# A change to a kernel

A Trainium2 kernel in raw Bass. Each change is traced through the code before it is run; then its result is given, and at the end why.

## The inputs

From the reference program:

~~~python
kernel_name = 'mk_early_fusion_embed_d1_tok_img768_r4_87c1d6'
~~~

The reference program's inputs, by name, type and shape:

~~~text
x: float32 [32, 3, 96, 96]
x_txt: int32 [32, 128]
L0_tok_ln1_g: float32 [768]
L0_tok_ln1_b: float32 [768]
L0_tok_W_lin: float32 [768, 192]
L0_tok_b_lin: float32 [192]
L0_tok_ln2_g: float32 [192]
L0_tok_ln2_b: float32 [192]
L0_tok_pos_embedding: float32 [1, 37, 192]
L0_tok_cls_token: float32 [1, 1, 192]
L0_txt_atom_configs: float32 [119, 28]
L0_txt_subshell_embeds: float32 [28, 192]
L0_txt_occupancy_embeds: float32 [28, 192]
L0_attn_w_qkv: float32 [192, 576]
L0_attn_w_out: float32 [192, 192]
L0_ffn_Ws: float32 [192, 8]
L0_ffn_bs: float32 [8]
L0_ffn_W1: float32 [8, 192, 768]
L0_ffn_b1: float32 [8, 768]
L0_ffn_W2: float32 [8, 768, 192]
L0_ffn_b2: float32 [8, 192]
~~~

## The kernel

This version passes the check below. Parts that the changes do not touch are left out, as marked.

~~~python
from contextlib import ExitStack
import math
import numpy as np
import concourse.bass as bass
from concourse import mybir
F32 = mybir.dt.float32
F16 = mybir.dt.float16
U8 = mybir.dt.uint8
BF16 = mybir.dt.bfloat16
I32 = mybir.dt.int32
ALU = mybir.AluOpType
ACT = mybir.ActivationFunctionType
AX = mybir.AxisListType
P = 128
B, C, IMG, PATCH = 32, 3, 96, 16
G = IMG // PATCH
NPATCH = G * G
NIMG = NPATCH + 1
TXT = 128
NAT, NCFG = 119, 28
S = NIMG + TXT
SK = NAT + NIMG
SP = TXT + 64
D = 192
DK = D // 2
H, DH = 12, 16
HG, HJ = 3, 4
E, F = 8, 768
FC = F // P
T = B * S
OB = -(-HG * SK // 32)
CAP = (T + P + 31) // 32 * 32
ROW = 196
C_ID = 195
EN = E + 1
DE = EN + D
H_RSTD, H_PROB, H_ID = DE, DE + 1, DE + 2
# ... lines 38 to 44 left out
QK_SCALE = 8.0
MAX_SCALE = 16.0
W_SCALE = 64.0
XS = 4
# ... lines 49 to 55 left out
IT = 2
# ... lines 57 to 83 left out
def spread(ap, axis, n):
    shape = list(ap.shape)
    shape[axis] = n
    return ap.broadcast_to(shape)
class Turn:
    def __init__(self, c, r=None, n=1):
        self.c, self.r, self.n = c, r, n
    def plus(self, d):
        return Turn(self.c + d, self.r, self.n)
    def lin(self, a, k=0):
        return a * self.c + k if self.r is None else self.r * (a * self.n) + (a * self.c + k)
    def of(self, m):
        return self.c // m if self.r is None else self.r * (self.n // m) + self.c // m
    def slot(self, m):
        return self.c % m
    def exists(self, count):
        return self.r is not None or 0 <= self.c < count
class Event:
    def __init__(self, sem, per=1):
        self.sem, self.per = sem, per
    def wait(self, eng, item, k=None):
        if item.r is None and item.c < 0:
            return
        eng.wait_ge(self.sem, item.lin(self.per, self.per if k is None else k))
def build(nc, x, x_txt, ln1_g, ln1_b, W_lin, b_lin, ln2_g, ln2_b, pos, cls_tok, cfg, sub_e, occ_e,
          w_qkv, w_out, Ws, bs, W1, b1, W2, b2, consts, out):
    ctx = ExitStack()
    with ctx:
# ... lines 112 to 115 left out
        def ev(name, per=1):
            return Event(sem(name), per)
        bank = [ctx.enter_context(nc.psum_tensor(f"bank{i}", [P, 512], F32)) for i in range(8)]
# ... lines 119 to 133 left out
        wo_hi = sb("wo_hi", [P, HG, DE], F16)
# ... lines 135 to 139 left out
        log_scale = sb("log_scale", [P, 1])
# ... lines 141 to 144 left out
        wstage1 = sb("wstage1", [P, F])
        wstage2 = sb("wstage2", [P, 3 * D])
        ximg = [sb(f"ximg{i}", [NIMG, DE]) for i in range(XS)]
        tab = sb("tab", [NAT, DE])
        seen = sb("seen", [NAT, B, 2])
        seen_now = [sb(f"seen_now{i}", [NAT, 2]) for i in range(XS)]
        sel = sb("sel", [P, P], F16)
# ... lines 152 to 156 left out
        hA = [sb(f"hA{i}", [NAT, DE]) for i in range(2)]
        q2 = [sb(f"q2_{i}", [P, HG, SK], F16) for i in range(2)]
        mxa = [sb(f"mxa{i}", [P, HG, P], BF16) for i in range(2)]
        mxb = [sb(f"mxb{i}", [P, HG, P + 64], BF16) for i in range(2)]
        recip = sb("recip", [P, OB])
        hrow = [sb(f"hrow{i}", [P, 2, E + ROW]) for i in range(XS)]
# ... lines 163 to 165 left out
        lg = sb("lg", [P, 2, E])
        lgm = sb("lgm", [P, 2])
        lgd = sb("lgd", [P, 2, E])
        lge = sb("lge", [P, 2, E])
        esum = sb("esum", [P, 2])
# ... lines 171 to 257 left out
        pa = [[sb(f"pa{i}_{j}", [NAT, HG * SK]) for j in range(HJ)] for i in range(2)]
# ... lines 259 to 262 left out
        oT = sb("oT", [P, OB * 32])
        den = sb("den", [P, OB * 32])
        w2_hi = sb("w2_hi", [P, E * FC * D], F16)
        w2_lo = sb("w2_lo", [P, E * FC * D], F16)
        w1_hi = sb("w1_hi", [P, E * 2 * F], F16)
        w1_lo = sb("w1_lo", [P, E * 2 * F], F16)
# ... lines 269 to 277 left out
        queue = sb("queue", [1, NW + 1, RS])
# ... lines 279 to 334 left out
        pool_apart = dve_apart = sp_apart = sem("steps_apart")
        part_in = [sem(f"part_in{i}") for i in range(XS)]
        v_in = [sem(f"v_in{i}") for i in range(XS)]
        txt_out = sem("txt_out")
        wo_step = sem("wo_step")
        w1_in, w2_in = ev("w1_in", 32), ev("w2_in", 16)
        w1_scaled, w2_scaled = ev("w1_scaled", 2), ev("w2_scaled", 2)
        w1_split, w2_split = ev("w1_split"), ev("w2_split")
        v_out = ev("v_out")
        q_st2 = ev("q_st2")
        max_text, max_img = ev("max_text", 4), ev("max_img", IT)
        text_taken, img_taken = ev("text_taken", 4), ev("img_taken", IT)
        max_rows = ev("max_rows")
        sc_a, sc_b = ev("sc_a", 4), ev("sc_b", IT)
        exp_a, exp_b = ev("exp_a", 4), ev("exp_b", IT)
# ... lines 350 to 356 stand in the diff
        tok_hot = ev("tok_hot")
        by_token = ev("by_token")
        row_text = ev("row_text")
        onehot = ev("onehot", 8)
        lg_exp = ev("lg_exp")
        prob = ev("prob", 2)
        ranks = ev("ranks")
        slots = ev("slots", 4)
        id_put = ev("id_put", 2)
# ... lines 366 to 383 left out
        def apart(eng, mark):
            eng.sem_inc(mark, 1)
# ... lines 386 to 427 left out
        def weight_piece(s):
            w = Turn(s.c // 2, s.r, s.n // 2)
            if s.r is None:
                return w, slice(w.c * F, w.c * F + F), slice(w.c * 3 * D, (w.c + 1) * 3 * D)
            return w, bass.ds(w.lin(F), F), bass.ds(w.lin(3 * D), 3 * D)
        block = ctx.enter_context(nc.Block())
        @block.sync
        def _(sp):
# ... lines 436 to 446 left out
            for t in range(2):
                sp.dma_start(bs_all[:, t, :], spread(bs.rearrange("(a e) -> a e", a=1), 0, P)).then_inc(route_w_in, 16)
# ... lines 449 to 452 left out
            def images_out(h):
                sp.wait_ge(img_ready, 2 + h)
                sp.dma_start(himg[h * IH:(h + 1) * IH, 1:NIMG, :].rearrange("i (n w) d -> i n w d", n=G),
# ... lines 456 to 460 left out
                        .then_inc(xp_in[h], 16)
            def load(l):
                s = l.slot(XS)
                src = l.c if l.r is None else l.lin(1)
                if 0 < l.c < HEAD and l.c % PER == 0:
                    tiles_out(sp, 1 + l.c // PER)
                if l.c == HEAD - 1:
# ... lines 468 to 473 stand in the diff
                             pimg[src][:, 2 * HG * NIMG:5 * HG * NIMG].rearrange("p (w n) -> p w n", n=NIMG))\
                    .then_inc(part_in[s], 16)
                sp.dma_start(mv[s][DH + 1:P:32, 0:HG, 0:NAT],
                             maskd[src].broadcast_to([HJ, HG, NAT])).then_inc(part_in[s], 16)
                sp.dma_start(seen_now[s][:], seen[:, l.c, :] if l.r is None else seen[:, bass.ds(l.lin(1), 1), :])\
                    .then_inc(part_in[s], 16)
            def load_values(q):
                s = q.slot(XS)
                src = q.c if q.r is None else q.lin(1)
                by_token.wait(sp, q.plus(-XS))
                vd = V[s][:, 1].rearrange("p (g j) d -> p g (j d)", j=HJ)
                vs = vimg[src][:, 0:H * 32].rearrange("r (g n) -> r g n", g=HG)
                sp.dma_start(vd[0:NIMG, :, 64:P], vs[:, :, 64:P]).then_inc(v_in[s], 16)
                sp.dma_start(vd[64:64 + NIMG, :, 0:64], vs[:, :, 0:64]).then_inc(v_in[s], 16)
                sp.dma_start(ximg[s][:], vimg[src][:, H * 32:VW]).then_inc(v_in[s], 16)
                sp.dma_start(tok[s][:], txtd[src].broadcast_to([NAT, P])).then_inc(v_in[s], 16)
            sp.wait_ge(idx_step, 3)
            sp.dma_start(txtd.rearrange("i a n -> i (a n)"), txt_f[:]).then_inc(txt_out, 16)
            images_out(0)
            sp.wait_ge(counted, 5)
# ... lines 494 to 512 left out
            def load_w1(e):
                w1_split.wait(sp, e.plus(-1))
                for half in range(2):
                    k = e.c // 2 * 3 + (2 if e.slot(2) else half)
                    sp.dma_start(wstage1[64 * half:64 * half + 64, :],
                                 w1_thirds[k if e.r is None else e.r * (e.n // 2 * 3) + k]).then_inc(w1_in.sem, 16)
            def load_w2(e):
                w2_split.wait(sp, e.plus(-1))
                sp.dma_start(wstage2[:].rearrange("p (c d) -> p c d", d=D),
                             w2_pieces[:, bass.ds((e.c if e.r is None else e.lin(1)) * 3, 3), :]).then_inc(w2_in.sem, 16)
            sp.wait_ge(late_ready, 2)
            load_w1(Turn(0))
            def step(l, m, q, a, w, p, n, s):
# ... lines 526 to 529 left out
                if a.exists(B):
                    e, _, _ = weight_piece(a)
# ... lines 532 to 537 left out
            def estep(t, h, y):
                if t.exists(NT):
# ... lines 540 to 545 left out
                    if t.plus(-RS).exists(NT):
                        sp.wait_ge(e_out[t.slot(RS)], t.plus(-RS).of(RS) * 16 + 16)
# ... lines 548 to 553 left out
        def _(pool):
# ... lines 555 to 584 left out
            def y_deviation(h):
# ... lines 586 to 588 left out
                pool.tensor_scalar(vary[:], mvy[:, :, 1], EPS, None, ALU.add).then_inc(y_rstd, 1)
# ... lines 590 to 592 left out
            def y_scale(h, w):
                pool.wait_ge(y_mid, G * h + w + 1)
                pool.tensor_scalar(img[h][:, w, :], yi[h][:, w, :], rstdy[:, w:w + 1], None, ALU.mult).then_inc(y_scaled, 1)
            def y_place(h, ws):
                pool.wait_ge(y_scaled, G * h + ws.stop)
                pool.tensor_tensor(img[h][:, ws, :], img[h][:, ws, :],
                                   posr[:, ws.start * D:ws.stop * D].rearrange("p (w d) -> p w d", d=D),
                                   ALU.add).then_inc(img_ready, 1)
            for i in range(2 * G):
                pool.wait_ge(patch_stats, i + 1)
                pool.tensor_scalar(vari[:, i:i + 1], mvi[:, i:i + 1, 1], EPS, None, ALU.add).then_inc(patch_rstd, 1)
                pool.wait_ge(patch_rstd, 2 * i + 1)
                pool.tensor_tensor(rstdi[:, i:i + 1], vari[:, i:i + 1], halfs[0:PR, 0:1], ALU.pow).then_inc(patch_rstd, 1)
                if i == 3:
                    pool.wait_ge(place_in, 16 * 5)
                    pool.tensor_tensor(posr[:].rearrange("p (w d) -> p w d", d=D),
                                       posr[:].rearrange("p (w d) -> p w d", d=D),
                                       spread(b2_all[0:PR, :].unsqueeze(1), 1, G), ALU.add).then_inc(pos_ready, 1)
                if i == 8:
                    pool.wait_ge(pos_ready, 1)
                if i == 7:
                    pool.wait_ge(b2_round, 2)
                    pool.tensor_tensor(b2low[:], b2r[:], b2x[0:1, :], ALU.subtract).then_inc(b2_split, 1)
# ... lines 616 to 627 left out
            def tile_scales(h):
                c = slice(HALF_TILES * h, HALF_TILES * h + HALF_TILES)
                pool.wait_ge(tile_mean, c.stop)
                pool.tensor_scalar(varp[:, c], mvp[:, c, 1], EPS, None, ALU.add).then_inc(tile_rstd, 1)
                pool.tensor_scalar(negp[:, c], mvp[:, c, 0], -1.0, None, ALU.mult).then_inc(tile_rstd, 1)
# ... lines 633 to 635 left out
                pool.tensor_tensor(shiftp[:, c], negp[:, c], rstdp[:, c], ALU.mult).then_inc(tile_rstd, 1)
                pool.tensor_tensor(stdp[:, c], varp[:, c], rstdp[:, c], ALU.mult).then_inc(tile_rstd, 1)
                pool.wait_ge(tile_rstd, 6 * h + 5)
                pool.tensor_scalar(stdp[:, c], stdp[:, c], 1.0 / W_SCALE, None, ALU.mult).then_inc(tile_rstd, 1)
            def tile_seconds(t):
# ... lines 641 to 647 left out
                else:
                    ni = n // NIMG
                    dk, dq, q = (pt[t % PT][:, 0:ni, w].rearrange("p i g n -> p i (g n)") for w in (2, 1, 3))
                    k = by_image(kh[t % 2][:, 0:HG * n])
                pool.tensor_scalar(dk, k, con[:, K_K2M:K_K2M + 1], con[:, K_K2A:K_K2A + 1], ALU.mult, ALU.add)\
                    .then_inc(tile_k2, 1)
                pool.wait_ge(tile_q1, t + 1)
                pool.tensor_scalar(dq, q, con[:, K_K2M:K_K2M + 1], con[:, K_QM:K_QM + 1], ALU.mult, ALU.add)\
                    .then_inc(tile_qm, 1)
            tile_scales(0)
            tile_seconds(0)
            tile_scales(1)
# ... lines 660 to 665 stand in the diff
                    ln2_rstd.wait(pool, n.plus(-1))
                    apart(pool, pool_apart)
                    pool.tensor_scalar(var2[:], sum2[:], 1.0 / D, EPS, ALU.mult, ALU.add).then_inc(ln2_rstd.sem, 1)
                    ln2_rstd.wait(pool, n, 1)
                    pool.tensor_tensor(hrow[c][:, :, H_RSTD], var2[:], halfs[:, 0:2], ALU.pow).then_inc(ln2_rstd.sem, 1)
                if p.exists(B):
                    v = p.slot(2)
                    pool.wait_ge(v_in[p.slot(XS)], p.of(XS) * 64 + 64)
                    by_token.wait(pool, p.plus(-2))
# ... lines 675 to 688 stand in the diff
                    apart(pool, pool_apart)
                    pool.tensor_copy(hrow[c][:, :, H_ID].bitcast(I32), ids[:]).then_inc(id_put.sem, 1)
                    pool.tensor_scalar(ids[:], ids[:], float(S), None, ALU.add).then_inc(id_put.sem, 1)
                    id_put.wait(pool, s)
                    slots.wait(pool, s)
                    prob.wait(pool, s)
                    ln2_rstd.wait(pool, s)
                    row_text.wait(pool, s)
                    apart(pool, pool_apart)
                    pool.indirect_dma_start(routed, bass.IndirectOffsetOnAxis(slot_i[d][:, 0:1], 0),
                                            hrow[c][:, 0, E:], None).then_inc(scattered[c], 16)
                    pool.indirect_dma_start(routed, bass.IndirectOffsetOnAxis(slot_i[d][0:NIMG, 1:2], 0),
                                            hrow[c][0:NIMG, 1, E:], None).then_inc(scattered[c], 16)
                if w.exists(B):
                    o_hi.wait(pool, w)
                    pool.tensor_tensor(otl[:], ot[:], oth[:], ALU.subtract).then_inc(o_lo.sem, 1)
# ... lines 705 to 717 left out
        def _(act):
# ... lines 719 to 721 left out
            act.dma_start(bl_all[:], spread(b_lin.rearrange("(a d) -> a d", a=1), 0, P)).then_inc(patch_w_in, 16)
# ... lines 723 to 726 left out
            for t, src in ((g2_all, ln2_g), (b2_all, ln2_b)):
                act.dma_start(t[:], spread(src.rearrange("(a d) -> a d", a=1), 0, P)).then_inc(place_in, 16)
            act.dma_start(posr[:], spread(pos[0, 1:NIMG, :].rearrange("(a n w) d -> a n (w d)", a=1, n=G), 0, IH))\
                .then_inc(place_in, 16)
            act.dma_start(clsr[:], spread(cls_tok[0], 0, B)).then_inc(place_in, 16)
            act.dma_start(posc[:], spread(pos[0, 0:1, :], 0, B)).then_inc(place_in, 16)
            for i in range(2 * G):
# ... lines 734 to 736 left out
                for c in range(2):
                    last = act.activation(xTi[i % 2][:, 3 * c:3 * c + 3, :],
                                          bank[2 * (i % 2) + c][:, 0:3 * PR].rearrange("p (c n) -> p c n", c=3),
                                          ACT.Copy)
                last.then_inc(act_patchT, 1)
                if 5 <= i < 7:
                    act.wait_ge(wo_step, 2 * (i - 5) + 1)
                    act.activation(wstage1[0:DK, (i - 5) * HG * P:(i - 4) * HG * P], bank[7][0:DK, 0:HG * P], ACT.Copy)\
                        .then_inc(wo_step, 1)
                if i == 4:
                    act.wait_ge(route_w_in, 80)
                    act.wait_ge(pool_zeroed, 2)
                    act.activation(b2x[0:1, :], b2r[:], ACT.Copy, scale=W_SCALE).then_inc(b2_round, 1)
                if i == 5:
                    act.wait_ge(b2_round, 1)
                    act.activation(b2r[:], b2r[:], ACT.Copy, scale=W_SCALE).then_inc(b2_round, 1)
# ... lines 753 to 766 stand in the diff
                act.wait_ge(tile_rstd, 6 + 6 * (t // HALF_TILES))
                if t >= 2:
                    act.wait_ge(tile_T, t - 1)
                act.activation(xnp[t % 2][0:n, :], x[0:n, :], ACT.Identity, bias=shiftp[0:n, t:t + 1],
                               scale=rstdp[0:n, t:t + 1]).then_inc(tile_norm, 1)
            def tile_round(t):
                n = tile_rows(t)
# ... lines 774 to 776 left out
                act.activation(xh[t % 2][:, :, 0:n], bank[t % 2][0:DK, 0:2 * n].rearrange("p (k n) -> p k n", k=2),
                               ACT.Copy).then_inc(tile_hi, 1)
            def tile_firsts(t):
# ... lines 780 to 784 left out
                act.activation(kh[t % 2][:, 0:HG * n], bank[2 + 2 * (t % 2)][:, 0:HG * n], ACT.Copy).then_inc(tile_kh, 1)
# ... lines 786 to 789 left out
                if t == 0:
                    act.activation(tabm[:, 1], src.rearrange("p (g n) -> p g n", n=n), ACT.Copy).then_inc(tile_q1, 1)
                else:
                    act.activation(pt[t % PT][:, 0:n // NIMG, 3].rearrange("p i g n -> p i (g n)"), by_image(src),
                                   ACT.Copy).then_inc(tile_q1, 1)
# ... lines 795 to 797 left out
                if t == 0:
                    act.activation(tab[:, 0:E], src[0:n, D:D + E], ACT.Copy, scale=stdp[0:n, t:t + 1])
                    act.activation(tab[:, E:EN], negp[0:n, t:t + 1], ACT.Copy)
                    act.activation(vtab[0:n, :, 0:DH], v, ACT.Copy, scale=1.0 / QK_SCALE).then_inc(tile_v, 1)
                else:
                    act.activation(vt[t % PT][0:n, H * 32:H * 32 + E], src[0:n, D:D + E], ACT.Copy, scale=stdp[0:n, t:t + 1])
                    act.activation(vt[t % PT][0:n, H * 32 + E:], negp[0:n, t:t + 1], ACT.Copy)
                    act.activation(vt[t % PT][0:n, 0:H * 32].rearrange("p (h d) -> p h d", d=32)[:, :, 0:DH], v, ACT.Copy,
                                   scale=1.0 / QK_SCALE).then_inc(tile_v, 1)
# ... lines 807 to 812 left out
                    tile_round(t)
                if t >= 1:
                    tile_firsts(t - 1)
            def step(l, m, q, a, w, p, n, s):
                if a.exists(B):
                    exps(a, 0)
# ... lines 819 to 832 stand in the diff
                    loaded, stage, hi, cols, scaled = ((w1_in, wstage1, w1_hi, d1, w1_scaled),
# ... lines 834 to 868 stand in the diff
            def estep(t, h, y):
                if t.exists(NT):
                    e_T.wait(act, t)
                    e_h.wait(act, t.plus(-2))
                    act.activation(xeh[t.slot(2)][:], bank[0][:, 0:2 * P].rearrange("p (k n) -> p k n", k=2),
                                   ACT.Copy).then_inc(e_hi.sem, 1)
                if h.exists(NT):
# ... lines 876 to 878 left out
                    for c in range(2):
                        e_h.wait(act, h, c + 1)
                        for m in range(3):
                            fc = 3 * c + m
                            last = act.activation(hf[s][:, fc, :], bank[2 + 2 * s + c][:, m * P:(m + 1) * P], ACT.Gelu,
                                                  bias=b1T[:, bass.ds(ex * FC + fc, 1)], scale=1.0 / W_SCALE)
# ... lines 885 to 887 left out
                    act.activation(hh[s][:, 3:, :], hf[s][:, 3:, :], ACT.Copy).then_inc(e_hh2.sem, 1)
# ... lines 889 to 891 left out
        def _(dve):
# ... lines 893 to 921 left out
            def normalize_patches(i):
# ... lines 923 to 927 left out
                dve.tensor_scalar(xni[i % 2][:].rearrange("p c (r q) -> p c r q", q=PATCH),
                                  xi[h][:].rearrange("p c (r w) -> p c r w", r=PATCH)[:, :, :, w * PATCH:(w + 1) * PATCH]
                                  .rearrange("p c (f r) q -> p (c f) r q", f=2),
                                  mvi[:, i, 0:1], rstdi[:, i:i + 1], ALU.subtract, ALU.mult).then_inc(patch_norm, 1)
            def y_out(i):
                dve.wait_ge(pe_patchY, i + 1)
                dve.tensor_tensor(yi[i // G][:, i % G, :], bank[4 + i % 2][0:PR, 0:D], bias_all[0:PR, :],
                                  ALU.add).then_inc(patch_y, 1)
# ... lines 936 to 949 left out
            def y_middle(h, w):
                dve.scalar_tensor_tensor(out=yi[h][:, w, :], in0=yi[h][:, w, :], scalar=mvy[:, w, 0:1],
                                         in1=g2_all[0:PR, :], op0=ALU.subtract, op1=ALU.mult).then_inc(y_mid, 1)
# ... lines 953 to 970 left out
            for i in range(2 * G):
# ... lines 972 to 1021 left out
                if 2 <= i < 6:
                    q = slice((i - 2) * B // 4, (i - 1) * B // 4)
                    dve.wait_ge(txt_ready, 1)
                    dve.tensor_tensor(same[:, q, :], spread(con[:, K_IOTA:K_IOTA + NAT].unsqueeze(1), 1, B // 4),
                                      spread(txtT[:, q].unsqueeze(2), 2, NAT), ALU.is_equal).then_inc(same_ready, 1)
                if i == 8:
# ... lines 1028 to 1031 left out
                    dve.tensor_scalar(seen[:, :, 1], seen[:, :, 0], 0.0, ABSENT, ALU.is_equal, ALU.mult).then_inc(counted, 1)
# ... lines 1033 to 1056 left out
            def tile_rest(t):
# ... lines 1058 to 1061 left out
                dve.tensor_tensor(xl[t % 2][:, :, 0:n], bank[t % 2][0:DK, 0:2 * n].rearrange("p (k n) -> p k n", k=2),
                                  xh[t % 2][:, :, 0:n], ALU.subtract).then_inc(tile_lo, 1)
            def tile_stacks(t):
# ... lines 1065 to 1076 left out
                dve.scalar_tensor_tensor(out=d1, in0=k, scalar=con[:, K_KLO:K_KLO + 1], in1=ps_k, op0=ALU.mult,
                                         op1=ALU.add).then_inc(tile_k1, 1)
                dve.wait_ge(tile_q1, t + 1)
                dve.tensor_tensor(dl, ps_q, q, ALU.subtract).then_inc(tile_ql, 1)
# ... lines 1081 to 1098 left out
            dve.memset(bank[6][:, HG * SK:OB * 32], 1.0).then_inc(banks_ready, 1)
            def take_max_img(f, u):
                if u == 0:
                    max_rows.wait(dve, f.plus(-2))
                max_img.wait(dve, f, u + 1)
                dve.tensor_reduce(mxb[f.slot(2)][:, :, 64 + 32 * (1 - u) + DH],
                                  bank[0][:, 0:HG * SK].rearrange("p (g n) -> p g n", g=HG),
                                  AX.X, ALU.max).then_inc(img_taken.sem, 1)
            def take_max_text(f, turn):
                j = (turn + 2) % HJ
                max_text.wait(dve, f, turn + 1)
                dve.tensor_reduce(mxa[f.slot(2)][0:NAT, :, 32 * j + DH],
                                  bank[7][0:NAT, 0:HG * SK].rearrange("p (g n) -> p g n", g=HG),
                                  AX.X, ALU.max).then_inc(text_taken.sem, 1)
# ... lines 1113 to 1209 stand in the diff
            dve.tensor_copy(pad_i[:], count[0:1, :]).then_inc(pads_i, 1)
            chain = [0]
            def link(ins):
                chain[0] += 1
                ins.then_inc(list_step, 1)
                dve.wait_ge(list_step, chain[0])
            link(dve.tensor_tensor(cnt_f[:], count[0:1, :], con[0:1, K_BASE:K_BASE + E], ALU.subtract))
            link(dve.tensor_scalar(cnt_i[:], cnt_f[:], float(P - 1), None, ALU.add))
            link(dve.tensor_scalar(cnt_i[:], cnt_i[:], P.bit_length() - 1, None, ALU.logical_shift_right))
            link(dve.tensor_copy(ntile[:], cnt_i[:]))
            link(dve.tensor_scalar(skip[:], ntile[:], -float(P), float(CAP), ALU.mult, ALU.add))
# ... lines 1221 to 1242 left out
            def normalize(n):
                s = n.slot(RS)
                dve.wait_ge(r_in[s], n.of(RS) * 32 + 32)
                e_T.wait(dve, n.plus(-2))
                dve.tensor_scalar(xe[n.slot(2)][:], R[s][:, R_X:R_X + 2 * P], R[s][:, 0:1],
                                  R[s][:, R_RSTD:R_RSTD + 1], ALU.add, ALU.mult).then_inc(e_norm.sem, 1)
            def estep(t, h, y):
                if t.exists(NT):
# ... lines 1251 to 1253 left out
                    dve.tensor_tensor(xeh[t.slot(2)][64:P, 1, :], bank[0][64:P, P:2 * P], xeh[t.slot(2)][64:P, 1, :],
                                      ALU.subtract).then_inc(e_lo.sem, 1)
                if t.plus(1).exists(NT):
                    normalize(t.plus(1))
                if h.exists(NT):
                    s = h.slot(2)
                    for c in range(2):
# ... lines 1261 to 1268 left out
                        dve.tensor_tensor(hl[s][:, m, :], hf[s][:, m, :], hh[s][:, m, :], ALU.subtract).then_inc(e_hl.sem, 1)
                if y.exists(NT):
# ... lines 1271 to 1273 left out
                    if o.exists(NT):
                        dve.wait_ge(e_out[o.slot(RS)], o.of(RS) * 16 + 16)
                    dve.scalar_tensor_tensor(out=res[y.slot(3)][:], in0=bank[6 + y.slot(2)][:, 0:D],
                                             scalar=R[s][:, R_PROB:R_PROB + 1], in1=R[s][:, R_X:R_X + D],
                                             op0=ALU.mult, op1=ALU.add).then_inc(e_res.sem, 1)
# ... lines 1279 to 1281 left out
        def _(pe):
# ... lines 1283 to 1413 left out
            def scores_text(a, k, h, j):
                rows, keys = slice(32 * j, 32 * j + 32), halves[h]
# ... lines 1416 to 1419 left out
            def scores_img(a, k, h, u):
                s, g, j = a.slot(XS), k // 2, 2 - 2 * h + 1 - u
                rows, r = slice(32 * j, 32 * j + 32), 64 * h
# ... lines 1423 to 1425 left out
            def max_scores_text(m, g, h, j):
                rows, queries = slice(32 * j, 32 * j + 32), halves[h]
                return pe.matmul(bank[7][queries, g * SK:(g + 1) * SK], qmT[rows, g, queries],
                                 mv[m.slot(XS)][rows, KM + g, :], start=True, stop=True)
            def max_scores_img(m, g, h, u):
                s, j = m.slot(XS), 2 - 2 * h + 1 - u
                rows, r = slice(32 * j, 32 * j + 32), 64 * h
                return pe.matmul(bank[0][r:r + NIMG, g * SK:(g + 1) * SK], st[s][rows, QM, g, :], mv[s][rows, KM + g, :],
                                 start=True, stop=True)
            def scores(a, m, turn):
                attends, rates = a.exists(B), m.exists(B)
                if attends:
# ... lines 1438 to 1455 stand in the diff
                            last_text = scores_text(a, k, h, turn)
                        if turn < IT:
                            for h in range(2):
                                last_img = scores_img(a, k, h, turn)
                            if k == 2 * HG - 1:
                                last_img.then_inc(sc_b.sem, 1)
                        if k == 2 * HG - 1:
                            last_text.then_inc(sc_a.sem, 1)
                    if rates:
                        if k < HG:
                            for h in range(2):
                                last = max_scores_text(m, k, h, (turn + 2) % HJ)
                            if k == HG - 1:
                                last.then_inc(max_text.sem, 1)
                            if turn < IT:
                                for h in range(2):
                                    last = max_scores_img(m, k, h, turn)
                                if k == HG - 1:
                                    last.then_inc(max_img.sem, 1)
            def weigh(a):
                s = a.slot(XS)
                v_out.wait(pe, a)
                pe.wait_ge(v_in[s], a.of(XS) * 64 + 64)
                o_norm.wait(pe, a.plus(-1))
                exp_a.wait(pe, a)
                exp_b.wait(pe, a)
                for g in range(HG):
                    for j in range(HJ):
                        last = pe.matmul(bank[6][32 * j:32 * j + 32, g * SK:(g + 1) * SK], V[s][0:NAT, 0, HJ * g + j, :],
                                         pa[a.slot(2)][j][0:NAT, g * SK:(g + 1) * SK], start=True, stop=False)
                    for j in range(HJ):
                        last = pe.matmul(bank[6][32 * j:32 * j + 32, g * SK:(g + 1) * SK], V[s][:, 1, HJ * g + j, :],
# ... lines 1488 to 1513 stand in the diff
                    pe.matmul(bank[1][:, o + E:o + 2 * E], ones[:], ohb[:, 0, :], start=False, stop=True)
# ... lines 1515 to 1551 stand in the diff
            w1_split.wait(pe, Turn(B // 2 - 1))
            w2_split.wait(pe, Turn(B // 2 - 1))
            pe.wait_ge(words_ready, 1)
            slots.wait(pe, Turn(B - 1))
            o_norm.wait(pe, Turn(B - 1))
            expert_of = expert_reader(pe)
            AHEAD = 2
            def expert_slices(weights, ex, size, parts, stationary):
                for i in range(0, len(parts), AHEAD):
                    group = [[w[:].bitcast(U8)[:, bass.ds(ex * (size * 2) + c0 * 2, n * 2)].bitcast(F16) for w in weights]
                             for c0, n in parts[i:i + AHEAD]]
# ... lines 1563 to 1628 left out
~~~

## The check

Each version is built for the chip and then run in the instruction-level simulator with its race detector on. The run must end, and the outputs must be finite and agree with the reference within bounds. A version can fail by a data race, a semaphore race, a deadlock, NaN or inf, wrong values, a read of memory that it has not written, or a refusal by the build. The simulator fills memory that was never written with NaN and refuses most reads of bytes that still belong to an earlier tile. The race detector takes semaphore waits and drains, with what follows from them, as order. Queue order serves between TensorE's matmuls and transposes, except in the row-tile case below; on another engine it does not order a compute instruction's write after an earlier compute instruction's read, whatever the distance. It also counts as data races, when nothing orders them, two engines on one PSUM bank and 32-partition quadrant, reads included; two matmuls from different row tiles of one tiling mode into one bank and quadrant; and two Pool instructions in which different Q7 cores both read or both write the same 16 partitions, the cores being counted from each operand's start partition. A wait on an engine's compute instruction covers its earlier compute instructions. Most reads of SBUF or PSUM bytes last written under another tensor's name are refused, padding included.

## Change 1, to the kernel above

~~~diff
--- before.py
+++ after.py
@@ -350,7 +350,7 @@
         pv = ev("pv")
         o_norm = ev("o_norm", 4)
         o_hi, o_lo = ev("o_hi"), ev("o_lo")
-        o_proj = ev("o_proj")
+        o_proj = ev("o_proj", 2)
         h_sum = ev("h_sum", 2)
         ln2_stats = ev("ln2_stats", 2)
         ln2_rstd = ev("ln2_rstd", 2)
@@ -468,6 +468,7 @@
                     for t in range(TILES - PT, TILES):
                         tiles_out(sp, t)
                 exp_a.wait(sp, l.plus(-XS))
+                v_out.wait(sp, l.plus(-XS))
                 sp.dma_start(st[s][:].rearrange("p w g n -> p (w g n)"), pimg[src][:, 0:3 * HG * NIMG])\
                     .then_inc(part_in[s], 16)
                 sp.dma_start(mv[s][:, :, NAT:SK],
@@ -660,6 +661,14 @@
             for t in range(1, TILES):
                 tile_seconds(t)
             def step(l, m, q, a, w, p, n, s):
+                if a.exists(B) and a.slot(2) == 1:
+                    e, cols, _ = weight_piece(a)
+                    w1_scaled.wait(pool, e)
+                    pool.tensor_tensor(w1_lo[:, cols], wstage1[:], w1_hi[:, cols], ALU.subtract).then_inc(w1_split.sem, 1)
+                if w.exists(B) and w.slot(2) == 1:
+                    e, _, cols = weight_piece(w)
+                    w2_scaled.wait(pool, e)
+                    pool.tensor_tensor(w2_lo[:, cols], wstage2[:], w2_hi[:, cols], ALU.subtract).then_inc(w2_split.sem, 1)
                 if n.exists(B):
                     c = n.slot(XS)
                     ln2_stats.wait(pool, n)
@@ -675,14 +684,6 @@
                     apart(pool, pool_apart)
                     pool.tensor_scalar(hot[v][:], tok[p.slot(XS)][:], con[0:NAT, K_PART:K_PART + 1], None, ALU.is_equal)\
                         .then_inc(tok_hot.sem, 1)
-                if a.exists(B) and a.slot(2) == 1:
-                    e, cols, _ = weight_piece(a)
-                    w1_scaled.wait(pool, e)
-                    pool.tensor_tensor(w1_lo[:, cols], wstage1[:], w1_hi[:, cols], ALU.subtract).then_inc(w1_split.sem, 1)
-                if w.exists(B) and w.slot(2) == 1:
-                    e, _, cols = weight_piece(w)
-                    w2_scaled.wait(pool, e)
-                    pool.tensor_tensor(w2_lo[:, cols], wstage2[:], w2_hi[:, cols], ALU.subtract).then_inc(w2_split.sem, 1)
                 if s.exists(B):
                     c, d = s.slot(XS), s.slot(2)
                     id_put.wait(pool, s.plus(-1))
@@ -753,14 +754,14 @@
             def exps(a, j):
                 if j == 0:
                     pv.wait(act, a.plus(-2))
+                sc_a.wait(act, a, j + 1)
+                gone = seen_now[a.slot(XS)][:, 1:2]
+                act.activation(pa[a.slot(2)][j][:], bank[4][0:NAT, 0:HG * SK], ACT.Exp,
+                               scale=float(D) ** -0.5 / QK_SCALE ** 2, bias=gone).then_inc(exp_a.sem, 1)
                 if j < IT:
                     sc_b.wait(act, a, j + 1)
                     act.activation(pb[a.slot(2)][j][:], bank[5][:, 0:HG * SK], ACT.Exp,
                                    scale=float(D) ** -0.5 / QK_SCALE ** 2).then_inc(exp_b.sem, 1)
-                sc_a.wait(act, a, j + 1)
-                gone = seen_now[a.slot(XS)][:, 1:2]
-                act.activation(pa[a.slot(2)][j][:], bank[4][0:NAT, 0:HG * SK], ACT.Exp,
-                               scale=float(D) ** -0.5 / QK_SCALE ** 2, bias=gone).then_inc(exp_a.sem, 1)
             def tile_normal(t):
                 n = tile_rows(t)
                 x = tab[:, EN:DE] if t == 0 else xp[t - 1]
@@ -819,14 +820,14 @@
                 if n.exists(B):
                     c = n.slot(XS)
                     ln2_rstd.wait(act, n.plus(-1), 1)
+                    row_text.wait(act, n)
                     h_sum.wait(act, n)
-                    row_text.wait(act, n)
                     for t in (1, 0):
                         act.activation(square[:, t, :], hrow[c][:, t, EN:DE], ACT.Square, bias=hrow[c][:, t, E:EN],
                                        accum_out=sum2[:, t:t + 1]).then_inc(ln2_stats.sem, 1)
                 if a.exists(B):
                     exps(a, 1)
-                    if a.r is None and a.c == 0:
+                    if a.c == 0:
                         act.wait_ge(himg_out[1], 16)
                         act.wait_ge(b2_low_in, 16)
                     e, d1, d2 = weight_piece(a)
@@ -834,35 +835,34 @@
                                                        (w2_in, wstage2, w2_hi, d2, w2_scaled))[a.slot(2)]
                     loaded.wait(act, e)
                     act.activation(hi[:, cols], stage[:], ACT.Copy, scale=W_SCALE).then_inc(scaled.sem, 1)
+                if q.exists(B):
+                    sc_a.wait(act, q.plus(-2))
+                    max_rows.wait(act, q)
+                    act.activation(q2[q.slot(2)][:].rearrange("p g n -> p (g n)"), bank[2][:, 0:HG * SK], ACT.Copy)\
+                        .then_inc(q_st2.sem, 1)
+                if a.exists(B):
+                    exps(a, 2)
+                    scaled.wait(act, e, 1)
+                    act.activation(stage[:], stage[:], ACT.Copy, scale=W_SCALE).then_inc(scaled.sem, 1)
+                    exps(a, 3)
                     pv.wait(act, a.plus(-XS))
                     times = seen_now[a.slot(XS)][:, 0:1]
                     act.activation(V[a.slot(XS)][0:NAT, 0, :, 0:DH + 1], vtab[:, :, 0:DH + 1], ACT.Copy, scale=times)\
                         .then_inc(v_out.sem, 1)
-                    exps(a, 2)
-                if q.exists(B):
-                    max_rows.wait(act, q)
-                    sc_a.wait(act, q.plus(-2))
-                    act.activation(q2[q.slot(2)][:].rearrange("p g n -> p (g n)"), bank[2][:, 0:HG * SK], ACT.Copy)\
-                        .then_inc(q_st2.sem, 1)
+                if n.exists(B):
+                    prob.wait(act, n.plus(-1), 1)
+                    onehot.wait(act, n, 4)
+                    act.activation(lge[:], lgd[:], ACT.Exp, bias=log_scale[:, 0:1]).then_inc(lg_exp.sem, 1)
                 if w.exists(B):
+                    o_proj.wait(act, w.plus(-1))
                     o_norm.wait(act, w)
-                    o_proj.wait(act, w.plus(-1))
                     act.activation(oth[:], ot[:], ACT.Copy).then_inc(o_hi.sem, 1)
-                if a.exists(B):
-                    exps(a, 3)
-                if n.exists(B):
-                    onehot.wait(act, n, 4)
-                    prob.wait(act, n.plus(-1), 1)
-                    act.activation(lge[:], lgd[:], ACT.Exp, bias=log_scale[:, 0:1]).then_inc(lg_exp.sem, 1)
                 if p.exists(B):
                     c = p.slot(XS)
-                    by_token.wait(act, p)
                     if p.plus(-XS).exists(B):
                         act.wait_ge(scattered[c], p.plus(-XS).of(XS) * 32 + 32)
+                    by_token.wait(act, p)
                     act.activation(hrow[c][:, 0, 0:DE], bank[3][:, 0:DE], ACT.Copy).then_inc(row_text.sem, 1)
-                if a.exists(B):
-                    scaled.wait(act, e, 1)
-                    act.activation(stage[:], stage[:], ACT.Copy, scale=W_SCALE).then_inc(scaled.sem, 1)
             attend_steps(act, step)
             pad_tiles(act, 1)
             expert_of = expert_reader(act)
@@ -1113,97 +1113,92 @@
             def step(l, m, q, a, w, p, n, s):
                 if m.exists(B):
                     take_max_img(m, 0)
+                    take_max_text(m, 0)
+                if w.exists(B):
+                    o_norm.wait(dve, w.plus(-1))
+                    pv.wait(dve, w)
+                    dve.transpose(oT[:], bank[6][:, 0:OB * 32]).then_inc(o_norm.sem, 1)
                 if s.exists(B):
+                    slots.wait(dve, s.plus(-1))
                     ranks.wait(dve, s)
-                    slots.wait(dve, s.plus(-1))
                     rk = bank[1][:, 2 * DE:2 * DE + 3 * E].rearrange("p (t e) -> p t e", t=3)
                     dve.tensor_tensor(rank[:], rk[:, 0:2, :], spread(count[:].unsqueeze(1), 1, 2), ALU.add).then_inc(slots.sem, 1)
-                if m.exists(B):
-                    take_max_text(m, 0)
+                if w.exists(B):
+                    o_norm.wait(dve, w, 1)
+                    dve.reciprocal(recip[:], oT[:].rearrange("p (b c) -> p b c", c=32)[:, :, DH]).then_inc(o_norm.sem, 1)
                 if s.exists(B):
                     slots.wait(dve, s, 1)
                     dve.tensor_tensor(rank[:], rank[:], ohb[:], ALU.mult).then_inc(slots.sem, 1)
                     dve.tensor_tensor(count[:], count[:], rk[:, 2, :], ALU.add).then_inc(slots.sem, 1)
+                if m.exists(B):
+                    take_max_text(m, 1)
+                    take_max_img(m, 1)
                 if s.exists(B):
-                    slots.wait(dve, s, 2)
                     if s.plus(-2).exists(B):
                         dve.wait_ge(scattered[s.plus(-2).slot(XS)], s.plus(-2).of(XS) * 32 + 32)
+                    slots.wait(dve, s, 2)
                     dve.tensor_reduce(slot_i[s.slot(2)][:], rank[:], AX.X, ALU.max).then_inc(slots.sem, 1)
-                if w.exists(B):
-                    pv.wait(dve, w)
-                    o_norm.wait(dve, w.plus(-1))
-                    apart(dve, dve_apart)
-                    dve.transpose(oT[:], bank[6][:, 0:OB * 32]).then_inc(o_norm.sem, 1)
-                if m.exists(B):
-                    take_max_img(m, 1)
-                if w.exists(B):
-                    o_norm.wait(dve, w, 1)
-                    dve.reciprocal(recip[:], oT[:].rearrange("p (b c) -> p b c", c=32)[:, :, DH]).then_inc(o_norm.sem, 1)
-                if m.exists(B):
-                    take_max_text(m, 1)
-                if w.exists(B):
-                    o_norm.wait(dve, w, 2)
-                    apart(dve, dve_apart)
-                    dve.transpose(den[:], spread(recip[:].unsqueeze(2), 2, 32)).then_inc(o_norm.sem, 1)
                 if n.exists(B):
                     c = n.slot(XS)
+                    onehot.wait(dve, n.plus(-1))
                     ln2_rstd.wait(dve, n)
-                    onehot.wait(dve, n.plus(-1))
                     apart(dve, dve_apart)
                     for t in range(2):
                         dve.scalar_tensor_tensor(out=lg[:, t, :], in0=hrow[c][:, t, 0:E],
                                                  scalar=hrow[c][:, t, H_RSTD:H_RSTD + 1], in1=bs_all[:, t, :],
                                                  op0=ALU.mult, op1=ALU.add).then_inc(onehot.sem, 1)
                 if w.exists(B):
+                    o_norm.wait(dve, w, 2)
+                    dve.transpose(den[:], spread(recip[:].unsqueeze(2), 2, 32)).then_inc(o_norm.sem, 1)
+                if m.exists(B):
+                    take_max_text(m, 2)
+                if p.exists(B):
+                    c, d = p.slot(XS), p.slot(2)
+                    by_token.wait(dve, p.plus(-2))
+                    o_proj.wait(dve, p, 1)
+                    dve.scalar_tensor_tensor(out=hA[d][:], in0=bank[3][0:NAT, 0:DE], scalar=1.0 / W_SCALE, in1=tab[:],
+                                             op0=ALU.mult, op1=ALU.add).then_inc(h_sum.sem, 1)
+                if w.exists(B):
+                    o_lo.wait(dve, w.plus(-1))
                     o_norm.wait(dve, w, 3)
-                    o_lo.wait(dve, w.plus(-1))
                     dve.tensor_tensor(ot[:].rearrange("p g n -> p (g n)"), bank[6][:, 0:HG * SK], den[:, 0:HG * SK],
                                       ALU.mult).then_inc(o_norm.sem, 1)
+                if m.exists(B):
+                    take_max_text(m, 3)
                 if n.exists(B):
                     onehot.wait(dve, n, 2)
                     dve.tensor_reduce(lgm[:], lg[:], AX.X, ALU.max).then_inc(onehot.sem, 1)
+                    lg_exp.wait(dve, n.plus(-1))
+                    onehot.wait(dve, n, 3)
+                    dve.tensor_tensor(lgd[:], lg[:], spread(lgm[:].unsqueeze(2), 2, E), ALU.subtract).then_inc(onehot.sem, 1)
                 if p.exists(B):
-                    c, d = p.slot(XS), p.slot(2)
-                    o_proj.wait(dve, p)
-                    by_token.wait(dve, p.plus(-2))
-                    dve.scalar_tensor_tensor(out=hA[d][:], in0=bank[1][0:NAT, 0:DE], scalar=1.0 / W_SCALE, in1=tab[:],
-                                             op0=ALU.mult, op1=ALU.add).then_inc(h_sum.sem, 1)
-                if p.exists(B):
-                    dve.wait_ge(v_in[c], p.of(XS) * 64 + 64)
                     if p.plus(-XS).exists(B):
                         dve.wait_ge(scattered[c], p.plus(-XS).of(XS) * 32 + 32)
-                    dve.scalar_tensor_tensor(out=hrow[c][0:NIMG, 1, 0:DE], in0=bank[1][0:NIMG, DE:2 * DE],
+                    dve.wait_ge(v_in[c], p.of(XS) * 64 + 64)
+                    o_proj.wait(dve, p)
+                    dve.scalar_tensor_tensor(out=hrow[c][0:NIMG, 1, 0:DE], in0=bank[1][0:NIMG, 0:DE],
                                              scalar=1.0 / W_SCALE, in1=ximg[c][:], op0=ALU.mult,
                                              op1=ALU.add).then_inc(h_sum.sem, 1)
                 if n.exists(B):
-                    onehot.wait(dve, n, 3)
-                    lg_exp.wait(dve, n.plus(-1))
-                    dve.tensor_tensor(lgd[:], lg[:], spread(lgm[:].unsqueeze(2), 2, E), ALU.subtract).then_inc(onehot.sem, 1)
-                if m.exists(B):
-                    take_max_text(m, 2)
-                if n.exists(B):
+                    c = n.slot(XS)
                     onehot.wait(dve, n, 4)
                     dve.scalar_tensor_tensor(out=first[:], in0=lgd[:], scalar=0.0,
                                              in1=con[:, K_FIRST:K_FIRST + 2 * E].rearrange("p (t e) -> p t e", t=2),
                                              op0=ALU.is_equal, op1=ALU.mult).then_inc(onehot.sem, 1)
-                if m.exists(B):
-                    take_max_text(m, 3)
-                if n.exists(B):
-                    c = n.slot(XS)
                     onehot.wait(dve, n, 5)
                     dve.tensor_reduce(firstm[:], first[:], AX.X, ALU.max).then_inc(onehot.sem, 1)
+                    prob.wait(dve, n.plus(-1))
                     lg_exp.wait(dve, n)
-                    prob.wait(dve, n.plus(-1))
                     dve.tensor_reduce(esum[:], lge[:], AX.X, ALU.add).then_inc(prob.sem, 1)
                     onehot.wait(dve, n, 6)
                     dve.scalar_tensor_tensor(out=oh[:], in0=first[:], scalar=1.0, in1=spread(firstm[:].unsqueeze(2), 2, E),
                                              op0=ALU.mult, op1=ALU.is_equal).then_inc(onehot.sem, 1)
-                    prob.wait(dve, n, 1)
-                    dve.reciprocal(hrow[c][:, :, H_PROB], esum[:]).then_inc(prob.sem, 1)
                     onehot.wait(dve, n, 7)
                     dve.scalar_tensor_tensor(out=ohb[:], in0=oh[:], scalar=1.0,
                                              in1=spread(con[:, K_VALID:K_VALID + 2].unsqueeze(2), 2, E),
                                              op0=ALU.mult, op1=ALU.mult).then_inc(onehot.sem, 1)
+                    prob.wait(dve, n, 1)
+                    dve.reciprocal(hrow[c][:, :, H_PROB], esum[:]).then_inc(prob.sem, 1)
             attend_steps(dve, step)
             last_b = Turn(B - 1)
             slots.wait(dve, last_b)
@@ -1438,18 +1433,22 @@
                     if turn == 0:
                         q_st2.wait(pe, a)
                         exp_b.wait(pe, a.plus(-1))
-                        exp_a.wait(pe, a.plus(-1))
-                    else:
-                        exp_b.wait(pe, a, min(turn, IT))
-                        exp_a.wait(pe, a, turn)
+                    elif turn <= IT:
+                        exp_b.wait(pe, a, turn)
                 if rates:
                     if turn == 0:
                         pe.wait_ge(part_in[m.slot(XS)], m.of(XS) * 64 + 64)
+                        img_taken.wait(pe, m.plus(-1))
                         text_taken.wait(pe, m.plus(-1))
-                        img_taken.wait(pe, m.plus(-1))
                     else:
+                        if turn <= IT:
+                            img_taken.wait(pe, m, turn)
                         text_taken.wait(pe, m, turn)
-                        img_taken.wait(pe, m, min(turn, IT))
+                if attends:
+                    if turn == 0:
+                        exp_a.wait(pe, a.plus(-1))
+                    else:
+                        exp_a.wait(pe, a, turn)
                 for k in range(2 * HG):
                     if attends:
                         for h in range(2):
@@ -1488,26 +1487,23 @@
                                          pb[a.slot(2)][1 - j % 2][:, g * SK:(g + 1) * SK], start=False, stop=True)
                 last.then_inc(pv.sem, 1)
             def output_projection(t):
-                rows, c0, c1, o = ((NAT, 0, NAT, 0), (NIMG, NAT, SK, DE))[t]
+                rows, c0, c1, out = ((NAT, 0, NAT, bank[3]), (NIMG, NAT, SK, bank[1]))[t]
                 n = 0
                 for g in range(HG):
                     for v, w in ((oth, wo_hi), (oth, wo_lo), (otl, wo_hi)):
-                        last = pe.matmul(bank[1][0:rows, o:o + DE], v[:, g, c0:c1], w[:, g, :],
+                        last = pe.matmul(out[0:rows, 0:DE], v[:, g, c0:c1], w[:, g, :],
                                          start=(n == 0), stop=(n == 3 * HG - 1))
                         n += 1
                 return last
-            def keep_busy(p, times):
-                if p.exists(B):
-                    row_text.wait(pe, p.plus(-1))
-                    for _ in range(times):
-                        pe.matmul(bank[3][:], sel[:], wo_hi[:].rearrange("p g d -> p (g d)")[:, 0:512], start=True, stop=True)
             def step(l, m, q, a, w, p, n, s):
                 scores(a, m, 0)
+                if w.exists(B):
+                    weigh(w)
                 if s.exists(B):
-                    onehot.wait(pe, s)
                     if p.plus(-1).exists(B):
                         h_sum.wait(pe, p.plus(-1))
                     slots.wait(pe, s.plus(-1), 3)
+                    onehot.wait(pe, s)
                     o = 2 * DE
                     pe.matmul(bank[1][:, o:o + E], tri[:], ohb[:, 0, :], start=True, stop=True)
                     pe.matmul(bank[1][:, o + E:o + 2 * E], tri[:], ohb[:, 1, :], start=True, stop=False)
@@ -1515,37 +1511,34 @@
                     pe.matmul(bank[1][:, o + 2 * E:o + 3 * E], ones[:], ohb[:, 0, :], start=True, stop=False)
                     pe.matmul(bank[1][:, o + 2 * E:o + 3 * E], ones[:], ohb[:, 1, :], start=False, stop=True)\
                         .then_inc(ranks.sem, 1)
-                if w.exists(B):
-                    weigh(w)
-                keep_busy(p, 2)
                 scores(a, m, 1)
                 if p.exists(B):
+                    row_text.wait(pe, p.plus(-1))
                     o_lo.wait(pe, p)
-                    h_sum.wait(pe, p.plus(-1))
-                    if s.exists(B):
-                        slots.wait(pe, s, 3)
-                    output_projection(0)
-                    output_projection(1).then_inc(o_proj.sem, 1)
-                scores(a, m, 2)
+                    output_projection(0).then_inc(o_proj.sem, 1)
                 if q.exists(B):
                     u = q.slot(2)
                     q_st2.wait(pe, q.plus(-1))
                     for g in range(HG):
                         pe.matmul(bank[2][:, g * SK:(g + 1) * SK], sel[:], mv[q.slot(XS)][:, QL + g, :], start=(g == 0), stop=False)
+                    img_taken.wait(pe, q)
                     text_taken.wait(pe, q)
-                    img_taken.wait(pe, q)
                     for g in range(HG):
                         pe.matmul(bank[2][:, g * SK:g * SK + NAT], mxa[u][:, g, :], neg_id[:, 0:NAT], start=False, stop=False)
                         for e in (0, 64):
                             last = pe.matmul(bank[2][:, g * SK + NAT:(g + 1) * SK], mxb[u][:, g, e:e + P],
                                              neg_id[:, e:e + NIMG], start=False, stop=(e == 64 and g == HG - 1))
                     last.then_inc(max_rows.sem, 1)
-                keep_busy(p, 3)
+                scores(a, m, 2)
+                if p.exists(B):
+                    h_sum.wait(pe, p.plus(-1))
+                    if s.exists(B):
+                        slots.wait(pe, s, 3)
+                    output_projection(1).then_inc(o_proj.sem, 1)
                 scores(a, m, 3)
                 if p.exists(B):
-                    h_sum.wait(pe, p)
                     tok_hot.wait(pe, p)
-                    row_text.wait(pe, p.plus(-1))
+                    h_sum.wait(pe, p, 1)
                     pe.matmul(bank[3][:, 0:DE], hot[p.slot(2)][:], hA[p.slot(2)][:], start=True, stop=True)\
                         .then_inc(by_token.sem, 1)
             attend_steps(pe, step)
~~~

### Trace

1. Hunks in order.
- `o_proj` becomes two increments per item.
- SP `load` gains `v_out.wait(sp, l.plus(-XS))`.
- Pool's two weight splits move to the head of the step.
- `exps` handles bank 4 before bank 5.
- ACT swaps some waits, relaxes `a.r is None and a.c == 0` to `a.c == 0`, and moves the `q2` copy, `V` copy, `lge`, `oth` and second stage scaling.
- DVE is reordered. It drops two `apart` calls, and `hA` now reads bank 3 and precedes the image sum.
- PE drops some waits in `scores`, puts projection 0 in bank 3 and projection 1 in bank 1 columns 0:201, removes `keep_busy`, and moves `weigh` and the `max_rows` group.

2. Projection counts. PE increments `o_proj` after text and again after image. For p=0, `o_proj.wait(dve, p, 1)` needs 1 and the later `o_proj.wait(dve, p)` needs 2; for p=31 they need 63 and 64. ACT's `o_proj.wait(act, w.plus(-1))` needs both, so `oth` is not overwritten while projection 1 reads it. `otl` on Pool waits for `o_hi` of w, which follows that ACT wait. All counts agree.

3. `h_sum` keeps two increments, now text first. PE's final matmul waits `h_sum.wait(pe, p, 1)`, value 2p+1, which is `hA`. ACT waits for 2n+2 before squaring both halves of `hrow`. `hA` uses `tab`, so the `v_in` wait can sit later, before `ximg` is read. `hA[d]` is protected by `by_token.wait(dve, p.plus(-2))`.

4. Does bank 3 collide? Projection 0 of p follows `row_text.wait(pe, p.plus(-1))`, so ACT's copy of the previous item is finished. DVE reads after o_proj 2p+1. The token matmul overwrites the bank only after `h_sum` 2p+1. ACT then waits `by_token`. The four accesses form a chain. Both matmul groups use full row tiles: K=128, then K=119. For p=0 the prologue's readers are behind the chain o_norm, o_hi, o_lo, whose ACT and DVE instructions follow the prologue on those engines.

5. Bank 1. Ranks occupy columns 402..425 and projection 1 columns 0..200. Ranks wait for `h_sum` of p-1 at full count and `slots.wait(pe, s.plus(-1), 3)`. Projection 1 waits for `h_sum` of p-1 and `slots.wait(pe, s, 3)`, the last DVE read of `rk`. Its `start` clears bank-wide bits in two quadrants, as the Trainium skill's PSUM page says, but data stays and each rank group is already closed. When p ends at 32, `p.plus(-1).exists(B)` still supplies the wait. No collision remains.

6. `scores` waits. Turn 1 waits exp_b 1, turn 2 waits exp_b 2, and turn 3 waits for none. With `turn < IT` and IT=2, turns 2 and 3 write neither bank 5 nor bank 0. The next item's turn 0 waits the full counts. Bank 4 waits `exp_a` each turn and bank 7 waits `text_taken` each turn, so different row tiles never meet unordered.

7. Does the `exps` order stall? In turns 0 and 1 PE increments `sc_a` before `sc_b`. ACT waiting on `sc_a` first needs nothing it has yet to produce, because `exp_b` is first demanded at the next turn.

8. `seen_now` and `V`. The `V` copy, which reads `seen_now` column 0, now follows exps 3, so `exp_a` no longer covers it. The new `v_out.wait` in `load` does, before SP overwrites that slot. `weigh` waits `v_out.wait(pe, a)`, and `V` is overwritten after `pv.wait(act, a.plus(-XS))`.

9. Can the moved `q2` copy deadlock? ACT now waits `sc_a.wait(act, q.plus(-2))` before `exps(a, 2)`. If q-2 were a, this would need turn 3, which needs exps 2. The offsets are in `attend_steps`, which is left out. The argument order and `q_st2.wait(pe, a)` at turn 0 fit q=a+1, making q-2=a-1 and already complete. They do not prove it, so a small risk stays. The other wait, `max_rows` of q, is issued by PE before scores 2. It needs `q_st2` of q-1, earlier takes and `o_lo` of p; with neighbouring stages one item apart these come from the previous step.

10. Full middle step with those offsets. PE scores 0 releases DVE's first takes and ACT's exps 0. PE `weigh` then lets DVE transpose, ranks let DVE form `rank`, and scores 1 needs only takes issued before the transpose. DVE takes text 1 and image 1. ACT's squares release Pool's rstd, which releases `lg`. Projection 0 and `max_rows` precede scores 2. DVE takes text 2, then reads bank 3. Projection 1 needs slots count 3, already reached. Scores 3 needs exps 2 and text 2. DVE finishes `ot`, text 3 and `lgd`; ACT then does `lge`, `oth` and `row_text`. No cycle appears.

11. Weight pieces. Even a scales w1, and Pool splits it at the head of the following odd step; odd a scales w2, split when w reaches that value. The second ACT scaling needs only scores 2 before it, so Pool's wait returns. `load_w1` and `load_w2` wait for the previous split. All Pool operands here start at partition 0, so the Q7 partition mapping is unchanged. In ACT, `e`, `stage` and `scaled` survive the `q` block.

12. DVE reuse. `lg` waits the full onehot count of n-1; `lgd` waits `lg_exp` of n-1; `first` and `oh` follow the numbered chain. With s=n-1, `ohb` is rewritten after `ranks` was awaited and after `slots.wait(dve, s, 2)` covered its DVE read. `lge` waits prob 1 of n-1, which is `esum`. `oT`, `recip` and `den` start after `o_norm` of w-1 at four; `ot` also waits `o_lo` of w-1. In the image sum `c` is still p's slot, and the last n block resets it.

13. `mxa` and `mxb` slots wait `max_rows` of f-2 ahead of the first take. PE rewrites bank 2 only after `q_st2` of q-1, and ACT reads it after `max_rows` of q. The `q2` slot being written is the other parity from a.

14. Any extra waits under `a.c == 0` would be `wait_ge` on thresholds the first item already met; no printed line clears them. The dropped `apart` calls increment a semaphore on which no printed line waits. `keep_busy` wrote only bank 3 values nobody consumed, and its `row_text` wait is now in front of projection 0. The expert phase reuses bank 3 after slots of item 31, whose chain passes ACT's squares, behind `row_text`.

15. Weighing: no fault was found. The riskiest new access is projection 0 into bank 3, closed by `row_text.wait(pe, p.plus(-1))` before it and `h_sum.wait(pe, p, 1)` after it. The remaining doubt is the unseen stage offset behind the moved `q2` copy. The forecast is a pass.

Verdict before the run: it passes the check (chance of passing: 84 in 100).

### Result

The version failed with a data race.

~~~text
RaceCondition: Single-core race (core 0)
WRITE(ximg0) without proper synchronization with prior op READ(ximg0) which is DVE instruction #263, but this WRITE is only synchronized with DVE instructions through #260. The current op is SDMA packets on HWDGE queue of SP (qSPDynamicHW) engines 0 (#108 on engine 0).
Prior Instruction I-4977 : DVE TensorScalarPtr wait:S[o_proj]>=2 out=[dt.float32@hrow0_set+204:[[408, 37], [1, 201]]] in=[dt.float32@bank1_set:[[512, 37], [1, 201]], 0.015625, dt.float32@ximg0_set:[[201, 37], [1, 201]]] op0=AluOpType.mult reverse0=False op1=AluOpType.add reverse1=False apply_transpose=False is_tensor_scalar_addr=False is_scalar_tensor_tensor=True is_tensor_tensor_scan=False negate_second_output=False  update:S[h_sum]++1
Current Instruction I-251 :  SP DMACopy out=[dt.float32@ximg0_set:[[201, 37], [1, 201]]] in=[dt.float32@vimg_set+86964:[[585, 37], [1, 201]]] queue=qSPDynamicHW mode=Copy oob_is_err=True cce_op=AluOpType.bypass single_packet=False ant_dge_precooked=True  update:S[v_in0]+=16
~~~

## Trying a fix

The refused write is SP's DMA into `ximg0`; the unordered prior read is DVE #263. That read waits `o_proj` for 2: the image sum of item 0. The source offset is 86964 = 4*37*585 + 384, so the DMA belongs to image 4, the next user of slot 0. `load_values` protects it only with `by_token.wait(sp, q.plus(-XS))`. Formerly PE issued the token matmul after `h_sum` reached 2, which covered both sums. Change 1 made that `h_sum.wait(pe, p, 1)` and moved `hA` first, so `by_token` proves only the text sum; the read of `ximg` comes later. A repair must order this DMA after the second `h_sum` increment. Waiting on SP does that and leaves PE's early token matmul intact. The other `load_values` targets, `V` and `tok`, have readers that `by_token` still covers.

~~~diff
--- before.py
+++ after.py
@@ -483,4 +483,5 @@
                 src = q.c if q.r is None else q.lin(1)
                 by_token.wait(sp, q.plus(-XS))
+                h_sum.wait(sp, q.plus(-XS))
                 vd = V[s][:, 1].rearrange("p (g j) d -> p g (j d)", j=HJ)
                 vs = vimg[src][:, 0:H * 32].rearrange("r (g n) -> r g n", g=HG)
~~~

For image 4 the new wait asks `h_sum` for 2, exactly the image sum of item 0; each later item adds 2. The existing `by_token` wait stays for `V` and `tok`. The risk is a deadlock from SP waiting longer, but that sum needs projection 1, its own old `v_in` and earlier takes, likely none of them behind this load. Bank 1 and `hrow` have their own full waits. A hidden second race remains possible. Chance of passing: 88 in 100.

The patched version passed the check.

The patched version passed, so SP's added `h_sum` wait cures the fault; it was not run on a chip. It also holds the `V` refills, which do not need it, behind the image sum; placed just before the `ximg` DMA it would not. Restoring PE's `h_sum.wait(pe, p)` would also mend it, but undo that part of the change. The try's "moved `hA` first" is false: `hA` already preceded the image sum. Its deadlock estimate guessed at left-out lines.

## Why change 1 failed

The deciding rule is the checker's: a DMA that overwrites a tile needs order, by waits or drains and what follows from them, after every earlier compute read of it, and a wait on an engine's compute instruction covers that engine's earlier compute instructions, not its later ones. Before the change the full `h_sum` count on PE stood ahead of `by_token` and protected the slot. The Trainium skill's architecture page calls unsynchronised access by parallel engines a real hazard, so a chip could read the later item's rows (not run).

The trace in hindsight. No step visited `load_values`. Step 3 saw that `h_sum.wait(pe, p, 1)` means 2p+1 and covers `hA` alone, yet checked only when `ximg` is filled: "the `v_in` wait can sit later, before `ximg` is read". It never asked who overwrites `ximg` afterwards. Its "now text first" is also false: the removed lines already issued `hA` before the image sum, so what changed is the count that PE awaits.

Step 8 did this kind of check for `seen_now`, where the change itself added a wait to `load`; the same question for `load_values` was not put. Step 15 is therefore false in "no fault was found", and it named `h_sum.wait(pe, p, 1)` as a closing line. That line does close bank 3's reuse, as step 4 argued, but it also opens the race. The remaining doubt was placed on the `q2` copy in step 9, where neither run reported anything. The counts in steps 2, 5 and 6 hold on recount.

To carry over. When a wait is lowered from an item's full count to a partial one, list every semaphore incremented behind it and each overwrite that relies on that semaphore, then check that the reads after the partial count are still covered.
